# A change to a kernel

A Trainium2 kernel in raw Bass. Each change is traced through the code before it is run; then its result is given, and at the end why.

## The reference

~~~python
import numpy as np
import jax
import jax.numpy as jnp
def _softmax(x, axis=-1):
    return jax.nn.softmax(x, axis=axis)
def _gelu(x):
    return jax.nn.gelu(x, approximate=True)
def _silu(x):
    return jax.nn.silu(x)
def _sigmoid(x):
    return jax.nn.sigmoid(x)
def _layernorm(x, axis=-1, eps=1e-05):
    m = jnp.mean(x, axis=axis, keepdims=True)
    v = jnp.var(x, axis=axis, keepdims=True)
    return (x - m) / jnp.sqrt(v + eps)
def _scatter_add(tgt, idx, src, axis=0):
    return tgt.at[idx].add(src)
def _segment_sum(src, seg, n):
    return jax.ops.segment_sum(src, seg, n)
kernel_name = 'mk_gnn_resnorm_d1_gnn_r8_f0331b'
def setup_inputs(seed: int=0):
    np.random.seed(seed)
    _w = jnp.asarray
    def _rec_inputs():
        import jax
        import jax.numpy as jnp
        _gk = jax.random.key(seed)
        x = -0.0002117 + 1 * jax.random.normal(jax.random.fold_in(_gk, 1), (6250, 512), jnp.float32)
        _s = jax.random.randint(jax.random.fold_in(_gk, 2), (50000,), 0, 6250, jnp.int32)
        _d = jax.random.randint(jax.random.fold_in(_gk, 3), (50000,), 0, 6250, jnp.int32)
        _loop = jnp.arange(6250, dtype=jnp.int32)
        src = jnp.concatenate([_s, _d, _loop])
        dst = jnp.concatenate([_d, _s, _loop])
        _o = jnp.argsort(dst, stable=True)
        src = src[_o]
        dst = dst[_o]
        return (x, src, dst)
    x, src, dst = _rec_inputs()
    def _L0_gnn_setup():
        import jax, jax.numpy as jnp
        import numpy as np
        N, D = (6250, 512)
        E = 50000
        P_POW, M_SCALE, EPS = (2, 2, 1e-10)
        def _layer_norm(x, gamma, beta, eps=1e-05):
            mu = jnp.mean(x, axis=-1, keepdims=True)
            var = jnp.mean(jnp.square(x - mu), axis=-1, keepdims=True)
            return (x - mu) * jax.lax.rsqrt(var + eps) * gamma + beta
        def _former(Q, V):
            Q = jax.nn.relu(_layer_norm(Q, 1.0, 0.0))
            H = jnp.sum(Q, axis=1, keepdims=True) ** P_POW
            m = (jnp.max(H) - jnp.min(H)) * M_SCALE
            H = jnp.pi / (2.0 * m) * H
            cosQ = Q * jnp.cos(H)
            sinQ = Q * jnp.sin(H)
            out = cosQ @ (cosQ.T @ V) + sinQ @ (sinQ.T @ V)
            norm = cosQ @ jnp.sum(cosQ, axis=0)[:, None] + sinQ @ jnp.sum(sinQ, axis=0)[:, None] + EPS
            return out / norm
        def _gcn(x, edge_index, Wg, bg):
            loop = jnp.arange(N, dtype=edge_index.dtype)
            src = jnp.concatenate([edge_index[0], loop])
            dst = jnp.concatenate([edge_index[1], loop])
            deg = jax.ops.segment_sum(jnp.ones_like(src, dtype=x.dtype), dst, num_segments=N)
            dinv = jax.lax.rsqrt(jnp.maximum(deg, 1e-12))
            coef = (dinv[src] * dinv[dst])[:, None]
            xw = x @ Wg
            return jax.ops.segment_sum(xw[src] * coef, dst, num_segments=N) + bg
        key = jax.random.key(seed)
        ks = jax.random.split(key, 10)
        s = 1.0 / np.sqrt(D)
        return {'x': jax.random.normal(ks[0], (N, D), dtype=jnp.float32), 'edge_index': jax.random.randint(ks[1], (2, E), 0, N, dtype=jnp.int64), 'Wq': jax.random.uniform(ks[2], (D, D), jnp.float32, -s, s), 'bq': jax.random.uniform(ks[3], (D,), jnp.float32, -s, s), 'Wv': jax.random.uniform(ks[4], (D, D), jnp.float32, -s, s), 'bv': jax.random.uniform(ks[5], (D,), jnp.float32, -s, s), 'Wg': jax.random.uniform(ks[6], (D, D), jnp.float32, -s, s), 'bg': jax.random.uniform(ks[7], (D,), jnp.float32, -s, s), 'gamma': jnp.ones((D,), jnp.float32), 'beta': jnp.zeros((D,), jnp.float32)}
    _L0_gnn_all = _L0_gnn_setup()
    _L0_gnn_in = {k: v for k, v in _L0_gnn_all.items() if k in ('Wq', 'bq', 'Wv', 'bv', 'Wg', 'bg', 'gamma', 'beta')}
    del _L0_gnn_all
    return {'x': x, 'src': src, 'dst': dst, 'L0_gnn_Wq': _L0_gnn_in['Wq'], 'L0_gnn_bq': _L0_gnn_in['bq'], 'L0_gnn_Wv': _L0_gnn_in['Wv'], 'L0_gnn_bv': _L0_gnn_in['bv'], 'L0_gnn_Wg': _L0_gnn_in['Wg'], 'L0_gnn_bg': _L0_gnn_in['bg'], 'L0_gnn_gamma': _L0_gnn_in['gamma'], 'L0_gnn_beta': _L0_gnn_in['beta']}
def reference(x, src, dst, L0_gnn_Wq, L0_gnn_bq, L0_gnn_Wv, L0_gnn_bv, L0_gnn_Wg, L0_gnn_bg, L0_gnn_gamma, L0_gnn_beta):
    import jax
    import jax.numpy as jnp
    def _L0_gnn_ref(x, edge_index, Wq, bq, Wv, bv, Wg, bg, gamma, beta):
        import jax, jax.numpy as jnp
        import numpy as np
        N, D = (6250, 512)
        E = 50000
        P_POW, M_SCALE, EPS = (2, 2, 1e-10)
        def _layer_norm(x, gamma, beta, eps=1e-05):
            mu = jnp.mean(x, axis=-1, keepdims=True)
            var = jnp.mean(jnp.square(x - mu), axis=-1, keepdims=True)
            return (x - mu) * jax.lax.rsqrt(var + eps) * gamma + beta
        def _former(Q, V):
            Q = jax.nn.relu(_layer_norm(Q, 1.0, 0.0))
            H = jnp.sum(Q, axis=1, keepdims=True) ** P_POW
            m = (jnp.max(H) - jnp.min(H)) * M_SCALE
            H = jnp.pi / (2.0 * m) * H
            cosQ = Q * jnp.cos(H)
            sinQ = Q * jnp.sin(H)
            out = cosQ @ (cosQ.T @ V) + sinQ @ (sinQ.T @ V)
            norm = cosQ @ jnp.sum(cosQ, axis=0)[:, None] + sinQ @ jnp.sum(sinQ, axis=0)[:, None] + EPS
            return out / norm
        def _gcn(x, edge_index, Wg, bg):
            loop = jnp.arange(N, dtype=edge_index.dtype)
            src = jnp.concatenate([edge_index[0], loop])
            dst = jnp.concatenate([edge_index[1], loop])
            deg = jax.ops.segment_sum(jnp.ones_like(src, dtype=x.dtype), dst, num_segments=N)
            dinv = jax.lax.rsqrt(jnp.maximum(deg, 1e-12))
            coef = (dinv[src] * dinv[dst])[:, None]
            xw = x @ Wg
            return jax.ops.segment_sum(xw[src] * coef, dst, num_segments=N) + bg
        Q = jax.nn.relu(x @ Wq + bq)
        V = x @ Wv + bv
        out = _former(Q, V) + _gcn(x, edge_index, Wg, bg) + V
        out = _layer_norm(out, gamma, beta)
        out = jax.nn.relu(out)
        return out
    edge_index = jnp.stack([src, dst])
    x = _layernorm(x + _L0_gnn_ref(x, edge_index, L0_gnn_Wq, L0_gnn_bq, L0_gnn_Wv, L0_gnn_bv, L0_gnn_Wg, L0_gnn_bg, L0_gnn_gamma, L0_gnn_beta), axis=-1)
    return x
_drawn_inputs = setup_inputs
def setup_inputs(seed=0):
    import zlib
    import numpy as np
    out = dict(_drawn_inputs(seed))
    spreads = {'L0_gnn_gamma': (1.0, 0.2), 'L0_gnn_beta': (0.0, 0.1)}
    factors = {}
    for name, (base, spread) in spreads.items():
        noise = np.random.default_rng([zlib.crc32(name.encode()), seed]).standard_normal(out[name].shape)
        drawn = base * np.exp(spread * noise) if base else spread * noise
        out[name] = jnp.asarray(drawn.astype(out[name].dtype))
    for name, factor in factors.items():
        out[name] = (out[name] * factor).astype(out[name].dtype)
    return out
~~~

## The kernel

This version passes the check below. Parts that the changes do not touch are left out, as marked.

~~~python
from contextlib import ExitStack
import numpy as np
import concourse.bass as bass
from concourse import mybir
F32 = mybir.dt.float32
F32R = mybir.dt.float32r
F16 = mybir.dt.float16
BF16 = mybir.dt.bfloat16
I32 = mybir.dt.int32
U32 = mybir.dt.uint32
U16 = mybir.dt.uint16
ALU = mybir.AluOpType
ACT = mybir.ActivationFunctionType
AX = mybir.AxisListType
P = 128
LEAD = 18
# ... lines 17 to 28 left out
def build_layer(nc, x, src, dst, Wq, bq, Wv, bv, Wg, bg, gamma, beta, out):
    N, D = x.shape
    E = src.shape[0]
    B = D // P
    TILES = -(-N // P)
    FULL = N // P
    TAIL = N - FULL * P
    CHUNKS = -(-E // P)
    GROUPS = -(-CHUNKS // P)
    GROUP, STAIRS = 9, 4
    HOTS = GROUP - STAIRS
    HIST_TILES = -(-CHUNKS // (3 * GROUP))
    SCALED = HIST_TILES + 4
    PER_TILE = 18
# ... lines 43 to 49 stand in the diff
    LN_EPS = 1e-5
    NORM_EPS = 1e-10
    FUSED = 12
    QV_TILES = TILES - FUSED
    QV_RING = 3
    STEPS = TILES * PER_TILE
# ... lines 56 to 71 left out
    with ctx:
        def sb(name, shape, dt):
            return ctx.enter_context(nc.sbuf_tensor(name, shape, dt))
# ... lines 75 to 81 left out
        pairs = sb("pairs", [P, PAIRS, PAIR], F32)
# ... lines 83 to 87 left out
        extra_hot = sb("extra_hot", [P, P], BF16)
        extra_index = sb("extra_index", [P, 1], U32)
        extra_dst = sb("extra_dst", [P, 1], F32)
        src_cols = sb("src_cols", [P, COLS], U16)
        dst_cols = sb("dst_cols", [P, COLS], F32)
        index_slots = sb("index_slots", [P, 2 * PER_TILE], U32)
        one_hot = sb("one_hot", [P, HOT, P], BF16)
# ... lines 95 to 101 stand in the diff
        own_scale = sb("own_scale", [P, TILES], F32)
        dst_slots = sb("dst_slots", [P, 2 * PER_TILE], F32)
        zeros_r = sb("zeros_r", [P, P], F32R)
        dinv = sb("dinv", [P, TILES], F32)
        cos_sin = sb("cos_sin", [P, 2 * TILES], F32)
        row_sum = sb("row_sum", [P, TILES], F32)
        schedule = sb("schedule", [1, 3 * TILES], I32)
        stats = sb("stats", [P, 6, 8], F32)
# ... lines 110 to 114 left out
        small = sb("small", [P, 16], F32)
        first_node = sb("first_node", [P, TILES], F32)
# ... lines 117 to 123 stand in the diff
        part = lambda n, w=COLS: nodes[:, n * COLS:n * COLS + w]
        dst_nat = part(0).bitcast(I32)
        src_nat = part(1).bitcast(I32)
        src_f = part(2)
        dst_i = part(3).bitcast(I32)
        mod_i = part(4).bitcast(I32)
        div_i = part(5).bitcast(I32)
        bias_raw = nodes[:, 12 * D:13 * D]
        neg = nodes[:, 40 * D:40 * D + COLS]
        degrees = nodes[:, 42 * D:42 * D + P]
        late = 44 * D
        dst_f = nodes[:, late:late + COLS]
        dst_mod = nodes[:, late + COLS:late + 2 * COLS]
        misc = nodes[:, late + 2 * COLS:late + 2 * COLS + 600]
# ... lines 138 to 145 left out
        stair_edge = combine[:, 0:3 * HIST_TILES * STAIRS]
        dst_div = extra_row[:, :].bitcast(BF16)[:, 0:COLS]
# ... lines 148 to 155 left out
        iota_bf = sb("iota_bf", [P, P], BF16)
        zero_bf = sb("zero_bf", [P, P], BF16)
        UNIT_AT, STAIR_AT = 0, 64
        raws = [nodes[:, (32 + n * B) * D:(32 + (n + 1) * B) * D].rearrange("p (k n) -> p k n", n=D)
                for n in range(3)]
        g_hi, g_lo = (gathered[:, n * B * D:(n + 1) * B * D].rearrange("p (b d) -> p b d", d=D) for n in range(2))
        row_ring = [gathered[:, n * PAIR:(n + 1) * PAIR] for n in range(RING)]
        def halves(row):
            return row[:, 0:D // 2].bitcast(F16), row[:, D // 2:D].bitcast(F16)
        def scale_of(row):
            return row[:, D:D + 1]
        def pairs_until(t):
            return 0 if t < SCALED else min(t - 3, (7 * (t - SCALED + 1)) // 2) if t < TILES else TILES
# ... lines 169 to 180 stand in the diff
            return ap[:, t * w:(t + 1) * w] if isinstance(t, int) else ap[:, bass.ds(t * w, w)]
        def dram_rows(ap, t, r):
            return ap[t * P:t * P + r, :] if isinstance(t, int) else ap[bass.ds(t * P, r), :]
# ... lines 184 to 190 left out
        def column(ap, c):
            return ap[:, c:c + 1] if isinstance(c, int) else ap[:, bass.ds(c, 1)]
# ... lines 193 to 199 stand in the diff
            "g_summed", "g_x_hi", "g_kept", "degrees_kept", "root_taken",
            "gcn_combined", "q_summed", "q_rect", "q_stats", "q_root", "q_scaled",
            "q_kept", "angle_ready", "cos_sin_ready", "m_summed", "m_hi", "moment_ready",
            "moment_hi", "sums_kept", "sums_turned", "cs_rounded", "o_products", "o_hi", "o_norm_ready", "o_stats1", "o_squared1", "o_squared2",
            "o_final", "o_scaled2", "dve_chain", "edges_f", "ident_ready", "raw_split",
            "edges_turned", "edges_kept", "limits_ready", "limits_turned", "ranges_ready",
            "ranges_turned", "schedule_ready", "dst_staged", "bins_used", "bins_ready", "g_x_split",
# ... lines 207 to 224 left out
        def wait_apart(eng, semaphore, value):
            value = eng.to_reg(value) if not isinstance(value, int) else value
            eng.wait_ge(s["setup_done"], 1)
            eng.wait_ge(semaphore, value)
# ... lines 229 to 255 left out
        def in_flight(begin, tiles, q):
            for t in range(tiles):
                if 0 <= q - begin(t) <= DRAIN:
# ... lines 259 to 275 stand in the diff
                    sp.wait_ge(s["degrees_summed"], 1)
                else:
                    sp.wait_ge(s["g_x_turned"], freed(t, 2 if t < WIDE + 2 else 4))
# ... lines 279 to 287 stand in the diff
            sp.dma_start(bias[:, 0, :], row(bq)).then_inc(s["bias_loaded"], 16)
            sp.dma_start(bias[:, 1, :], row(bv)).then_inc(s["bias_loaded"], 16)
            sp.dma_start(bias_raw, row(bg)).then_inc(s["bias_loaded"], 16)
            def xt_view(t):
                return dram_rows(turned_x, t, P).rearrange("p (l d) -> p l d", d=D)
            def xt_store(t):
                sp.wait_ge(s["g_x_split"], done(t))
                both = plain(operands[:, :, :]).rearrange("p (l n) d -> p l n d", l=2)[:, :, t % 4, :]
                sp.dma_start(xt_view(t), both).then_inc(xt_stored[t % 4], 16)
            def table_store(t):
                sp.wait_ge(s["pair_split"], t + 1)
                sp.dma_start(dram_rows(table, t, P), pairs[:, t % PAIRS, :]).then_inc(pair_stored[t % PAIRS], 16)
            def x_load(t, j):
                sp.wait_ge(s["q_summed"], done(nth(FULL - QV_RING + j)) if t < QV_RING else freed(nth(t), QV_RING))
                both = plain(operands[:, :, :]).rearrange("p (l n) d -> p l n d", l=2)[:, :, 1 + j, :]
                sp.dma_start(both, xt_view(t)).then_inc(x_loaded[j], 16)
# ... lines 304 to 314 left out
            for n in range(4):
                sp.wait_ge(xt_stored[n], 16 * len(range(n, QV_TILES, 4)))
# ... lines 317 to 320 left out
            for n in range(PAIRS):
                sp.wait_ge(pair_stored[n], 16 * len(range(n, TILES, PAIRS)))
            def own_load(seq):
                sp.wait_ge(s["own_added"], freed(seq, 1))
                sp.dma_start(own_rows, dram_rows(table, seq, P)).then_inc(s["own_loaded"], 16)
            def combine_load(seq):
                sp.wait_ge(s["combined_stored"], seq * 16)
                sp.dma_start(combine[:, :], dram_rows(values, seq, P)).then_inc(s["combine_loaded"], 16)
            def v_load(g, t):
                sp.wait_ge(s["m_split"], freed(g, 2))
                sp.dma_start(stage[:, g % 2, :], dram_rows(values, t, P)).then_inc(mv_loaded[g % 2], 16)
            def combined_load(n):
                sp.wait_ge(o_stored[n % 4], n // 4 * 16)
                sp.wait_ge(s["combined_stored"], n * 16 + 16)
                sp.dma_start(stage[:, 2 + n % 4, :], dram_rows(combined, n, P)).then_inc(oc_loaded[n % 4], 16)
            def out_x_load(n, r):
                sp.wait_ge(s["o_stats2"], freed(n, 2))
                sp.dma_start(stage[0:r, n % 2, :], dram_rows(x, n, r)).then_inc(ox_loaded[n % 2], 16)
            for q in range(-HEAD, STEPS):
# ... lines 340 to 342 left out
                if q >= 0 and k == 8:
                    sp.wait_ge(v_stored[v_slot(seq)], 16 * (v_stores_before(seq) + 1))
# ... lines 345 to 348 left out
                if q == ANGLES:
                    for t in (FULL - 1, FULL, QV_TILES - 3, QV_TILES - 2, QV_TILES - 1):
                        sp.wait_ge(v_stored[v_slot(t)], 16 * (v_stores_before(t) + 1))
                    sp.wait_ge(s["v_kept"], done(TILES - 1))
                    sp.wait_ge(s["q_biased"], done(TILES - 1))
                    sp.dma_start(bias[:, 1, :], row(bg)).then_inc(s["rows_bias_loaded"], 16)
                    sp.dma_start(bias[:, 0, :], row(gamma)).then_inc(s["rows_bias_loaded"], 16)
# ... lines 356 to 362 left out
                if q == OUT_AT:
                    sp.wait_ge(s["moment_split"], 8)
                    sp.dma_start(bias[:, 1, :], row(beta)).then_inc(s["rows_bias_loaded"], 16)
# ... lines 366 to 369 left out
                        out_x_load(n, rows_of(n))
            for n in range(4):
# ... lines 372 to 379 stand in the diff
            pool.affine_select(out=ident[:, :], in_=ident[:, :], compare_op=ALU.not_equal, fill=1.0, base=0,
                               pattern=[[-1, P]], channel_multiplier=1).then_inc(s["consts_set"], 1)
            pool.iota(node_id[:, :], pattern=[[1, P]], base=0, channel_multiplier=0,
                      allow_small_or_imprecise_dtypes=True)
            pool.iota(iota_bf[:, :], pattern=[[1, P]], base=0, channel_multiplier=0,
                      allow_small_or_imprecise_dtypes=True)
            pool.iota(chunk_id, pattern=[[P, GROUPS]], base=0, channel_multiplier=1,
                      allow_small_or_imprecise_dtypes=True)
            pool.iota(first_node[:, :], pattern=[[P, TILES]], base=0, channel_multiplier=0,
                      allow_small_or_imprecise_dtypes=True)
            pool.memset(zero_bf[:, :], 0.0).then_inc(s["consts_set"], 1)
            pool.sem_inc(s["chunk_indexed"], LEAD)
            pool.sem_inc(s["extra_indexed"], LEAD)
            pool.memset(undo, 0.0).then_inc(s["undo_ready"], 1)
            pool.wait_ge(s["undo_ready"], 1)
            pool.affine_select(out=undo, in_=undo, compare_op=ALU.not_equal, fill=0.5, base=0,
                               pattern=[[-1, P]], channel_multiplier=1).then_inc(s["undo_ready"], 1)
            pool.wait_ge(s["undo_ready"], 2)
            pool.affine_select(out=undo, in_=undo, compare_op=ALU.not_equal, fill=-0.5, base=1,
                               pattern=[[-1, P]], channel_multiplier=1).then_inc(s["undo_ready"], 1)
            pool.wait_ge(s["undo_ready"], 3)
            pool.affine_select(out=undo[:, 0:1], in_=undo[:, 0:1], compare_op=ALU.not_equal, fill=0.5, base=1 - P,
                               pattern=[[-1, 1]], channel_multiplier=1).then_inc(s["undo_ready"], 1)
# ... lines 403 to 407 left out
            def lay_out(seq):
                first = pool.value_load(column(schedule, seq), min_val=0, max_val=CHUNKS - 1)
                surplus = surplus_of(pool, seq)
# ... lines 411 to 418 stand in the diff
            def gather_tile(seq, surplus):
                at = seq % 2 * PER_TILE
                pool.wait_ge(s["chunk_indexed"], done(seq))
                following = None
                for k in range(PER_TILE):
# ... lines 424 to 427 left out
                    pool.indirect_dma_start(
                        out=plain(row_ring[k % RING]), out_offset=None, in_=table,
                        in_offset=bass.IndirectOffsetOnAxis(ap=index_slots[:, at + k:at + k + 1], axis=0)
                    ).then_inc(landed[k % RING], 16)
                with pool.If(surplus > 0):
                    first, end = surplus_range(pool, seq)
# ... lines 434 to 440 stand in the diff
                        pool.indirect_dma_start(
                            out=extra_row[:, :], out_offset=None, in_=table,
                            in_offset=bass.IndirectOffsetOnAxis(ap=extra_index[:, :], axis=0)
# ... lines 444 to 450 left out
        def _(act):
            for name in ("g_x_hi", "g_kept", "stairs_ready", "q_rect", "q_root",
                         "q_kept", "m_hi", "o_hi", "o_root1", "o_root2", "o_scaled2"):
                act.sem_inc(s[name], LEAD)
# ... lines 455 to 460 stand in the diff
                x_hi = operands[:, t % 4, :].rearrange("p (b c) -> p b c", c=P)[:, :, 0:r]
                act.wait_ge(s["g_x_turned"], done(t))
# ... lines 463 to 471 left out
            def square(n):
                act.wait_ge(s["g_kept"], done(n))
                act.wait_ge(s["squared"], n)
                act.activation(squares_out, tile_of(nodes, n), ACT.Square, accum_out=column(row_square, n))\
                    .then_inc(s["squared"], 1)
            def pair_hi(n):
                act.wait_ge(s["factors_ready"], factors_for(n))
                act.wait_ge(pair_stored[n % PAIRS], n // PAIRS * 16)
                act.activation(halves(pairs[:, n % PAIRS, :])[0], tile_of(nodes, n), ACT.Copy,
                               scale=column(row_factor, n)).then_inc(s["pair_hi"], 1)
            def stairs(b):
# ... lines 483 to 486 left out
                last.then_inc(s["stairs_ready"], 1)
# ... lines 488 to 498 left out
            def q_normalise(t):
                q, st = q_tile(t), stats[:, nth(t) % 3, :]
                act.wait_ge(s["q_scaled"], done(nth(t)))
                act.activation(q, q, ACT.Relu, scale=st[:, 3:4], bias=st[:, 4:5],
                               accum_out=column(row_sum, t)).then_inc(s["q_kept"], 1)
            def beside_g(u):
                if QV_TILES <= u - 1 < TILES:
                    v_store(u - 1)
                    q_rectify(u - 1)
                if QV_TILES <= u - 2 < TILES:
                    q_root(u - 2)
                if QV_TILES <= u - 3 < TILES:
                    q_normalise(u - 3)
            g_step(0, 0, P)
            g_step(1, 1, P)
            for t in range(0, TILES):
                if t == 0:
                    act.wait_ge(s["columns_ready"], 1)
# ... lines 517 to 527 left out
                if t == 12:
                    act.wait_ge(s["bias_summed"], 1)
# ... lines 530 to 532 left out
                if t == 36:
                    act.wait_ge(s["raw_split"], 1 + 2 * B)
# ... lines 535 to 548 left out
            def store_combined(seq):
                act.wait_ge(s["gcn_combined"], done(seq))
                act.dma_start(dram_rows(combined, seq, P), combine[:, 0:D]).then_inc(s["combined_stored"], 16)
# ... lines 552 to 564 left out
            def o_round(n, slot):
                act.wait_ge(s["o_turned"], done(n))
# ... lines 567 to 623 left out
        def _(dve):
            def linked(name, item, count):
                step = [0]
                def link(ins, apart=False):
                    step[0] += 1
                    ins.then_inc(s[name], 1)
                    if apart:
                        wait_apart(dve, s[name], item * count + step[0])
                    else:
                        dve.wait_ge(s[name], item * count + step[0])
                return link
            link = linked("dve_chain", 0, 0)
            for name in ("g_x_split", "bins_ready", "own_added", "gcn_combined",
                         "v_kept", "q_biased", "q_stats", "q_scaled", "m_split", "o_split", "o_norm_ready",
                         "o_stats1", "o_stats2", "o_final", "chunk_hot"):
# ... lines 639 to 673 stand in the diff
            down = lambda ap: ap.unsqueeze(2).to_broadcast(wide)
            def factors(a, b):
                square, scale, factor = row_square[:, a:b], row_scale[:, a:b], row_factor[:, a:b]
                dve.wait_ge(s["squared"], b)
                link(dve.tensor_tensor(square, square, dinv[:, a:b], ALU.mult))
                link(dve.tensor_tensor(square, square, dinv[:, a:b], ALU.mult))
                link(dve.tensor_scalar(scale.bitcast(I32), square.bitcast(I32), 24, 23,
# ... lines 681 to 683 left out
                dve.tensor_tensor(own_scale[:, a:b], scale, dinv[:, a:b], ALU.mult)
                dve.tensor_tensor(factor, factor, dinv[:, a:b], ALU.mult).then_inc(s["factors_ready"], 1)
            def pair_split(n):
                pair = pairs[:, n % PAIRS, :]
                hi, lo = halves(pair)
                dve.wait_ge(s["pair_hi"], n + 1)
# ... lines 690 to 695 stand in the diff
                if 3 <= t < 3 + 4 * B and t % 2:
                    n, b = 1 + (t - 3) // (2 * B), (t - 3) // 2 % B
                    dve.wait_ge(s["raw_rounded"], n + 1)
                    dve.tensor_tensor(weights[:, 2 * n - 1, b, :], raws[n][:, b, :], plain(weights[:, 2 * n - 2, b, :]),
                                      ALU.subtract).then_inc(s["raw_split"], 1)
                if t == HIST_TILES:
                    dve.wait_ge(s["degrees_summed"], 1)
                    dve.tensor_copy(degrees, banks[5][:, 0:P]).then_inc(s["degrees_flat"], 1)
                if t == HIST_TILES + 1:
                    dve.wait_ge(s["degrees_turned"], 1)
                    dve.tensor_scalar(dinv[:, :], banks[6][:, 0:TILES], 1.0, 1e-12, ALU.add, ALU.max)                        .then_inc(s["degrees_kept"], 1)
# ... lines 707 to 747 left out
                if t == 41:
                    link(dve.tensor_tensor(col[0:TILES, 1:2], col[0:TILES, 1:2], col[0:TILES, 2:3], ALU.max))
                    dve.tensor_tensor(col[0:TILES, 3:4], col[0:TILES, 1:2], col[0:TILES, 2:3], ALU.subtract)                        .then_inc(s["ranges_ready"], 1)
# ... lines 751 to 753 left out
                if t == 45:
                    dve.wait_ge(s["schedule_ready"], 1)
                    dve.sem_inc(s["setup_done"], 1)
# ... lines 757 to 766 left out
            def g_split(t, n, r):
# ... lines 768 to 771 left out
                dve.tensor_tensor(x_lo, turned, plain(x_hi), ALU.subtract).then_inc(s["g_x_split"], 1)
            def v_keep(t):
# ... lines 774 to 776 left out
                dve.tensor_tensor(stage[:, 3 + slot, :], banks[2 + t % QV_RING if t < QV_TILES else 5][:, :], bias[:, 1, :],
                                  ALU.add).then_inc(s["v_kept"], 1)
            def q_bias(t):
                dve.wait_ge(s["q_summed"], done(nth(t)))
                dve.tensor_tensor(q_tile(t), banks[5 + t % QV_RING if t < QV_TILES else 0][:, :], bias[:, 0, :],
                                  ALU.add).then_inc(s["q_biased"], 1)
# ... lines 783 to 788 left out
            def q_factors(t):
                st = stats[:, nth(t) % 3, :]
                link = linked("factors_linked", nth(t), 1)
                dve.wait_ge(s["q_root"], done(nth(t)))
# ... lines 793 to 802 stand in the diff
                    q_factors(u - 3)
            g_split(0, 0, P)
            g_split(1, 1, P)
# ... lines 806 to 811 stand in the diff
                    bins(3 * t + 1)
                    bins(3 * t + 2)
                beside_g(t)
                between_tiles(t)
            for n in range(pairs_until(TILES - 2), pairs_until(TILES - 1)):
                pair_split(n)
            for group in FACTOR_GROUPS:
                if group[2] == TILES:
# ... lines 820 to 842 stand in the diff
                dve.wait_ge(s["combine_loaded"], seq * 16 + 16)
                dve.wait_ge(s["own_loaded"], seq * 16 + 16)
                link = linked("own_linked", seq, 1)
                hi, lo = halves(own_rows)
                link(dve.scalar_tensor_tensor(combine[:, :], hi, column(own_scale, seq), combine[:, :],
                                              ALU.mult, ALU.add))
                dve.scalar_tensor_tensor(combine[:, :], lo, column(own_scale, seq), combine[:, :],
                                         ALU.mult, ALU.add).then_inc(s["own_added"], 1)
            def extra_chunks(seq, surplus):
                with dve.If(surplus > 0):
                    with dve.Fori(0, surplus):
# ... lines 854 to 860 stand in the diff
                dve.wait_ge(s["own_added"], done(seq))
                dve.wait_ge(s["gcn_summed"], done(seq))
                dve.scalar_tensor_tensor(combine[:, :], gcn_banks[seq % 2][:, :], column(dinv, seq), combine[:, :],
                                         ALU.mult, ALU.add).then_inc(s["gcn_combined"], 1)
# ... lines 865 to 867 left out
            def spread_extremes():
# ... lines 869 to 873 left out
                dve.tensor_scalar(small[:, 1:2], small[:, 1:2], -1.0, None, ALU.mult).then_inc(s["spread_step"], 1)
            def scale_angles():
# ... lines 876 to 881 left out
                dve.tensor_scalar(small[0:1, 6:7], small[0:1, 5:6], PI, None, ALU.mult).then_inc(s["spread_step"], 1)
            def reduce_angles():
# ... lines 884 to 893 left out
                dve.tensor_scalar(pair[:, :, 0], turns, -1.0, HALF_PI, ALU.mult, ALU.add).then_inc(s["angle_ready"], 1)
            def split_angles():
                dve.wait_ge(s["cs_rounded"], 1)
                dve.tensor_tensor(both_parts[:, :], ident[0:4, 0:2], ident[0:4, 2:4], ALU.add)
                dve.tensor_tensor(cs[:, :, 2:4], pair, plain(cs[:, :, 0:2]), ALU.subtract).then_inc(s["cs_split"], 1)
            def m_split(sweep, t):
# ... lines 900 to 905 left out
                dve.scalar_tensor_tensor(v_lo, stage[:, slot, :], column(cos_sin, t * 2 + sweep),
                                         plain(v_hi), ALU.mult, ALU.subtract).then_inc(s["m_split"], 1)
            def moments(sweep):
# ... lines 909 to 918 left out
                else:
                    dve.wait_ge(s["moment_split"], 4)
                for b in range(B):
                    at = 2 * b + sweep
                    dve.scalar_tensor_tensor(stage[:, 2 + b, :], bias[:, 1, :], moment_sums[:, at:at + 1],
                                             banks[3 + b][:, :], ALU.mult, ALU.add).then_inc(s["moment_ready"], 1)
                for b in range(B):
                    dve.wait_ge(s["moment_hi"], 4 * sweep + b + 1)
                    dve.tensor_tensor(weights[:, 2 * sweep + 1, b, :], stage[:, 2 + b, :],
                                      plain(weights[:, 2 * sweep, b, :]), ALU.subtract)\
                        .then_inc(s["moment_split"], 1)
            def o_split(n, slot):
                dve.wait_ge(s["o_hi"], done(n))
                dve.tensor_tensor(operands[:, 2 * slot + 1, :], turned_banks[slot][:, :],
                                  plain(operands[:, 2 * slot, :]), ALU.subtract).then_inc(s["o_split"], 1)
            def o_norm(n, slot):
# ... lines 935 to 943 left out
                dve.tensor_scalar(st[:, 4:6], pair, st[:, 7:8], None, ALU.mult).then_inc(s["o_norm_ready"], 1)
# ... lines 945 to 1038 left out
        def _(pe):
            for name in ("g_x_turned", "g_summed", "bins_used", "chunk_summed", "gcn_summed",
                         "v_summed", "q_summed", "m_summed", "o_turned", "o_normed", "o_products"):
                pe.sem_inc(s[name], LEAD)
            pe.sem_inc(s["extra_summed"], LEAD)
            extras_done = pe.alloc_register("pe_extras")
            pe.reg_mov(extras_done, 0)
            def products(out_ap, pairs, start, stop):
                for n, ((a_hi, a_lo), (b_hi, b_lo)) in enumerate(pairs):
                    pe.matmul(out_ap, a_hi, b_hi, start=start and n == 0, stop=False, skip_group_check=True)
                    pe.matmul(out_ap, a_hi, b_lo, start=False, stop=False, skip_group_check=True)
                    last = pe.matmul(out_ap, a_lo, b_hi, start=False, stop=stop and n == len(pairs) - 1,
# ... lines 1051 to 1065 stand in the diff
                    pe.matmul(banks[6][:, 0:TILES], ident[:, :], degrees[:, UNIT_AT:UNIT_AT + TILES],
                              start=True, stop=False, skip_group_check=True)
                    pe.matmul(banks[6][:, 0:TILES], undo, degrees[:, STAIR_AT:STAIR_AT + TILES],
                              start=False, stop=True, skip_group_check=True).then_inc(s["degrees_turned"], 1)
                if t == 37:
                    pe.wait_ge(s["limits_ready"], 1)
                    pe.matmul(banks[6][0:TILES, 0:P], lim_lo, ident[:, :], start=True, stop=True)
# ... lines 1073 to 1090 left out
            def bins(b):
                half = b % 2
                pe.wait_ge(s["bins_ready"], done(b))
                pe.wait_ge(s["stairs_ready"], done(b))
# ... lines 1095 to 1107 left out
            def qv_beside_g(t):
                if t == QV_TILES:
                    pe.wait_ge(s["raw_split"], 1 + 2 * B)
# ... lines 1111 to 1116 left out
            def g_tile(t, n, r):
# ... lines 1118 to 1127 left out
                if t < HIST_TILES:
                    bins(3 * t + 1)
                    bins(3 * t + 2)
                if t == HIST_TILES - 1:
                    pe.matmul(banks[5][:, 0:P], zero_bf[:, :], zero_bf[:, :], start=False, stop=True,
                              skip_group_check=True).then_inc(s["degrees_summed"], 1)
                between_tiles(t)
# ... lines 1135 to 1141 stand in the diff
                g_tile(t, t % 2, rows_of(t))
            def chunk(seq, k):
# ... lines 1144 to 1147 left out
                pe.matmul(gcn_banks[seq % 2][:, :], one_hot[:, k % HOT, :], hi, start=k == 0, stop=False,
# ... lines 1149 to 1151 left out
            def end_tile(seq, surplus):
                with pe.If(surplus > 0):
                    with pe.Fori(0, surplus):
                        had = pe.snap(extras_done)
                        pe.wait_ge(s["extra_ready"], had + 1)
# ... lines 1157 to 1236 left out
            def o_turn(n, slot):
                pe.wait_ge(s["o_split"], freed(n, 2))
                pe.wait_ge(s["o_norm_ready"], freed(n, 2))
                turn(turned_banks[slot], q_tile(n), P).then_inc(s["o_turned"], 1)
# ... lines 1241 to 1321 left out
~~~

## The check

Each version is built for the chip and then run in the instruction-level simulator with its race detector on. The run must end, and the outputs must be finite and agree with the reference within bounds. A version can fail by a data race, a semaphore race, a deadlock, NaN or inf, wrong values, a read of memory that it has not written, or a refusal by the build. The simulator fills memory that was never written with NaN and refuses most reads of bytes that still belong to an earlier tile. The race detector takes semaphore waits and drains, with what follows from them, as order. Queue order serves between TensorE's matmuls and transposes, except in the row-tile case below; on another engine it does not order a compute instruction's write after an earlier compute instruction's read, whatever the distance. It also counts as data races, when nothing orders them, two engines on one PSUM bank and 32-partition quadrant, reads included; two matmuls from different row tiles of one tiling mode into one bank and quadrant; and two Pool instructions in which different Q7 cores both read or both write the same 16 partitions, the cores being counted from each operand's start partition. A wait on an engine's compute instruction covers its earlier compute instructions. Most reads of SBUF or PSUM bytes last written under another tensor's name are refused, padding included.

## Change 1, to the kernel above

~~~diff
--- before.py
+++ after.py
@@ -43,7 +43,7 @@
     RING = 9
     HOT = 6
     PAIRS = 4
-    EARLY_SQUARES = 16
+    EARLY_SQUARES = 8
     AHEAD = 12
     LAY_OUT = 11
     COLS = GROUPS * P
@@ -95,7 +95,7 @@
         ident = sb("ident", [P, P], F32)
         ident_r = sb("ident_r", [P, P], F32R)
         node_id = sb("node_id", [P, P], F32)
-        tile_nodes = sb("tile_nodes", [P, 2, P], F32)
+        squares_out = sb("squares_out", [P, D], BF16)[:, :]
         row_square = sb("row_square", [P, TILES], F32)
         row_scale = sb("row_scale", [P, TILES], F32)
         row_factor = sb("row_factor", [P, TILES], F32)
@@ -117,7 +117,7 @@
         ones = sb("ones", [1, P], F32)
         banks = [bank(f"bank{n}") for n in range(8)]
         gcn_banks = banks[0:2]
-        edge_banks = banks[6], banks[7], banks[0], banks[4]
+        edge_banks = banks[6], banks[7], banks[0], banks[6]
         sum_rows = stage[0:4, 2, :]
         turned_banks = banks[2], banks[7]
         ln_eps = small[:, 15:16]
@@ -169,12 +169,11 @@
         def squares_until(t):
             if t < HIST_TILES:
                 return min(t + 1, EARLY_SQUARES)
-            return min(t + 1, EARLY_SQUARES + 2 * (t - HIST_TILES + 1))
-        FACTOR_GROUPS = [(0, 16, SCALED - 1), (16, 22, SCALED), (22, 28, SCALED + 3), (28, 34, SCALED + 6),
+            return min(t + 1, EARLY_SQUARES + 3 * (t - HIST_TILES + 1))
+        FACTOR_GROUPS = [(0, 14, SCALED - 1), (14, 22, SCALED + 1), (22, 28, SCALED + 3), (28, 34, SCALED + 6),
                          (34, 40, SCALED + 9), (40, 45, SCALED + 11), (45, TILES, TILES)]
         def factors_for(n):
             return 1 + sum(n >= b for a, b, t in FACTOR_GROUPS)
-        squares_out = tile_nodes[:, :, :].rearrange("p a n -> p (a n)").bitcast(BF16)
         def plain(ap):
             return ap.bitcast(F32)
         def tile_of(ap, t, w=D):
@@ -193,7 +192,7 @@
         s = {}
         for name in (
             "setup_done", "pads_set", "dst_loaded", "src_loaded", "bias_loaded", "g_x_turned",
-            "pair_hi", "pair_split", "factors_ready", "squared", "tile_ids", "own_added", "own_linked", "own_loaded", "combined_stored",
+            "pair_hi", "pair_split", "factors_ready", "squared", "own_added", "own_linked", "own_loaded", "combined_stored",
             "combine_loaded", "m_split", "v_kept", "q_biased", "rows_bias_loaded",
             "moment_split", "o_turned", "consts_set", "columns_ready", "undo_ready", "stairs_ready", "bias_summed", "degrees_flat", "degrees_turned", "chunk_indexed", "extra_indexed",
             "chunk_summed", "extra_landed", "extra_summed", "raw_rounded",
@@ -259,17 +258,20 @@
                     yield t, q - begin(t)
         @block.sync
         def _(sp):
+            whole, left = (GROUPS - 1) * P, E // P - (GROUPS - 1) * P
+            def edge_views(nat):
+                return nat.rearrange("p (g e) -> p g e", e=P)
+            def full_groups(ap, nat, arrived):
+                sp.dma_start(edge_views(nat)[:, 0:GROUPS - 1, :],
+                             ap[0:whole * P].rearrange("(g p e) -> p g e", p=P, e=P)).then_inc(arrived, 16)
+            def last_group(ap, nat, arrived):
+                sp.dma_start(edge_views(nat)[0:left, GROUPS - 1, :],
+                             ap[whole * P:(whole + left) * P].rearrange("(p e) -> p e", e=P)).then_inc(arrived, 16)
+                sp.dma_start(edge_views(nat)[left:left + 1, GROUPS - 1, 0:E - E // P * P],
+                             ap[E // P * P:E].rearrange("(p e) -> p e", p=1)).then_inc(arrived, 16)
+            full_groups(dst, dst_nat, s["dst_loaded"])
             sp.wait_ge(s["pads_set"], 1)
-            for ap, nat, arrived in ((dst, dst_nat, s["dst_loaded"]), (src, src_nat, s["src_loaded"])):
-                view = nat.rearrange("p (g e) -> p g e", e=P)
-                whole = (GROUPS - 1) * P
-                left = E // P - whole
-                sp.dma_start(view[:, 0:GROUPS - 1, :],
-                             ap[0:whole * P].rearrange("(g p e) -> p g e", p=P, e=P)).then_inc(arrived, 16)
-                sp.dma_start(view[0:left, GROUPS - 1, :],
-                             ap[whole * P:(whole + left) * P].rearrange("(p e) -> p e", e=P)).then_inc(arrived, 16)
-                sp.dma_start(view[left:left + 1, GROUPS - 1, 0:E - E // P * P],
-                             ap[E // P * P:E].rearrange("(p e) -> p e", p=1)).then_inc(arrived, 16)
+            last_group(dst, dst_nat, s["dst_loaded"])
             def g_load(t):
                 r, n = rows_of(t), x_slot(t)
                 if t in (WIDE + 2, WIDE + 3):
@@ -279,9 +281,10 @@
                 sp.dma_start(stage[0:r, n, :], dram_rows(x, t, r)).then_inc(g_x_loaded[n], 16)
             def raw_load(raw, weight, arrived):
                 sp.dma_start(raw, weight.rearrange("(k p) n -> p k n", p=P)).then_inc(s[arrived], 16)
-            raw_load(raws[0], Wg, "g_raw_loaded")
             g_load(0)
             g_load(1)
+            full_groups(src, src_nat, s["src_loaded"])
+            last_group(src, src_nat, s["src_loaded"])
             raw_load(raws[1], Wq, "q_raw_loaded")
             raw_load(raws[2], Wv, "v_raw_loaded")
             row = lambda v: v.rearrange("(a n) -> a n", a=1).to_broadcast([P, D])
@@ -372,8 +375,9 @@
                 sp.wait_ge(o_stored[n], 16 * len(range(n, TILES, 4)))
         @block.gpsimd
         def _(pool):
-            pool.memset(dst_nat, -1)
-            pool.memset(src_nat, 0).then_inc(s["pads_set"], 1)
+            whole = (GROUPS - 1) * P
+            pool.memset(dst_nat[:, whole:COLS], -1)
+            pool.memset(src_nat[:, whole:COLS], 0).then_inc(s["pads_set"], 1)
             pool.memset(nodes[:, FULL * D:], 0.0)
             pool.memset(ident[:, :], 0.0).then_inc(s["consts_set"], 1)
             pool.wait_ge(s["consts_set"], 1)
@@ -411,8 +415,8 @@
                 at = seq % 2 * PER_TILE
                 if seq >= 2:
                     pool.wait_ge(s["chunk_hot"], done(chunk_number(seq - 2, PER_TILE - 1)))
-                pool.tensor_copy(dst_slots[:, at:at + PER_TILE], dst_cols[:, bass.ds(first, PER_TILE)])\
-                    .then_inc(s["dst_staged"], 1)
+                pool.tensor_scalar(dst_slots[:, at:at + PER_TILE], dst_cols[:, bass.ds(first, PER_TILE)], float(seq * P),
+                                   None, ALU.subtract).then_inc(s["dst_staged"], 1)
                 pool.tensor_copy(index_slots[:, at:at + PER_TILE], src_cols[:, bass.ds(first, PER_TILE)])\
                     .then_inc(s["chunk_indexed"], 1)
                 return surplus
@@ -434,7 +438,7 @@
                     with pool.Fori(first + PER_TILE, end) as c:
                         had = pool.snap(extras_done)
                         wait_apart(pool, s["extra_summed"], had + LEAD)
-                        pool.tensor_copy(extra_dst[:, :], column(dst_cols, c))
+                        pool.tensor_scalar(extra_dst[:, :], column(dst_cols, c), float(seq * P), None, ALU.subtract)
                         pool.tensor_copy(extra_index[:, :], column(src_cols, c))\
                             .then_inc(s["extra_indexed"], 1)
                         wait_apart(pool, s["extra_indexed"], had + (1 + LEAD))
@@ -455,6 +459,7 @@
             def round_weight(n, name, hi):
                 act.wait_ge(s[name], 16)
                 act.copy(hi, raws[n]).then_inc(s["raw_rounded"], 1)
+            act.dma_start(raws[0], Wg.rearrange("(k p) n -> p k n", p=P)).then_inc(s["g_raw_loaded"], 16)
             round_weight(0, "g_raw_loaded", g_hi)
             def g_step(t, n, r):
                 turned = banks[1 + n][:, :].rearrange("p (b c) -> p b c", c=P)[:, :, 0:r]
@@ -639,35 +644,32 @@
                 dve.sem_inc(s[name], LEAD)
             extras_done = dve.alloc_register("dve_extras")
             dve.reg_mov(extras_done, 0)
-            dve.wait_ge(s["consts_set"], 3)
-            dve.wait_ge(s["dst_loaded"], 48)
-            dve.wait_ge(s["src_loaded"], 48)
-            dve.tensor_copy(dst_f, dst_nat).then_inc(s["edges_f"], 1)
-            dve.tensor_copy(src_f, src_nat).then_inc(s["edges_f"], 1)
-            dve.tensor_copy(ident_r[:, :], ident[:, :]).then_inc(s["ident_ready"], 1)
             dve.memset(plain(zeros_r[:, :]), 0.0).then_inc(s["ident_ready"], 1)
             dve.memset(ln_eps, LN_EPS)
             dve.memset(ones[:, :], 1.0).then_inc(s["ident_ready"], 1)
-            for n, ap in enumerate((dst_cols, src_cols)):
+            dve.memset(row_sum[:, :], 0.0)
+            dve.wait_ge(s["consts_set"], 3)
+            dve.tensor_copy(ident_r[:, :], ident[:, :]).then_inc(s["ident_ready"], 1)
+            dve.wait_ge(s["dst_loaded"], 48)
+            dve.tensor_copy(dst_f, dst_nat).then_inc(s["edges_f"], 1)
+            dve.wait_ge(s["raw_rounded"], 1)
+            dve.tensor_tensor(g_lo, raws[0], plain(g_hi), ALU.subtract).then_inc(s["raw_split"], 1)
+            def keep_columns(n, ap):
                 dve.wait_ge(s["edges_turned"], 2 * n + 1)
                 dve.tensor_copy(ap[:, 0:B * P], edge_banks[2 * n][:, :]).then_inc(s["edges_kept"], 1)
                 dve.wait_ge(s["edges_turned"], 2 * n + 2)
                 dve.tensor_copy(ap[:, B * P:COLS], edge_banks[2 * n + 1][:, 0:COLS - B * P]).then_inc(s["edges_kept"], 1)
-                if n == 0:
-                    dve.wait_ge(s["edges_kept"], 2)
-                    link(dve.tensor_copy(dst_i, dst_cols[:, :]))
-                    link(dve.tensor_scalar(mod_i, dst_i, P - 1, None, ALU.bitwise_and))
-                    link(dve.tensor_scalar(div_i, dst_i, 7, None, ALU.arith_shift_right))
-                    link(dve.tensor_copy(dst_mod, mod_i))
-                    link(dve.tensor_copy(dst_div, div_i))
-                    link(dve.tensor_scalar(stair_edge.rearrange("p (b c) -> p b c", c=STAIRS),
-                                           dst_mod[:, 0:3 * HIST_TILES * GROUP]
-                                           .rearrange("p (b c) -> p b c", c=GROUP)[:, :, HOTS:GROUP],
-                                           -1.0, 0.5, ALU.mult, ALU.add))
-            dve.wait_ge(s["edges_kept"], 4)
-            dve.memset(row_sum[:, :], 0.0).then_inc(s["columns_ready"], 1)
-            dve.wait_ge(s["raw_rounded"], 1)
-            dve.tensor_tensor(g_lo, raws[0], plain(g_hi), ALU.subtract).then_inc(s["raw_split"], 1)
+            keep_columns(0, dst_cols)
+            dve.wait_ge(s["edges_kept"], 2)
+            link(dve.tensor_copy(dst_i, dst_cols[:, :]))
+            link(dve.tensor_scalar(mod_i, dst_i, P - 1, None, ALU.bitwise_and))
+            link(dve.tensor_scalar(div_i, dst_i, 7, None, ALU.arith_shift_right))
+            link(dve.tensor_copy(dst_mod, mod_i))
+            link(dve.tensor_copy(dst_div, div_i))
+            dve.tensor_scalar(stair_edge.rearrange("p (b c) -> p b c", c=STAIRS),
+                              dst_mod[:, 0:3 * HIST_TILES * GROUP].rearrange("p (b c) -> p b c", c=GROUP)[:, :, HOTS:GROUP],
+                              -1.0, 0.5, ALU.mult, ALU.add).then_inc(s["columns_ready"], 1)
+            dve.wait_ge(s["columns_ready"], 1)
             nat = dst_f.rearrange("p (g e) -> p g e", e=P)
             wide = [P, TILES, GROUPS]
             across = lambda ap: ap.unsqueeze(1).to_broadcast(wide)
@@ -690,6 +692,11 @@
                 dve.scalar_tensor_tensor(lo, tile_of(nodes, n), column(row_factor, n), hi, ALU.mult, ALU.subtract)
                 dve.tensor_copy(scale_of(pair), column(row_scale, n)).then_inc(s["pair_split"], 1)
             def between_tiles(t):
+                if t == 6:
+                    dve.wait_ge(s["src_loaded"], 48)
+                    dve.tensor_copy(src_f, src_nat).then_inc(s["edges_f"], 1)
+                if t == 8:
+                    keep_columns(1, src_cols)
                 if t == 1:
                     dve.wait_ge(s["bias_loaded"], 48)
                     dve.tensor_tensor(bias[:, 1, :], bias[:, 1, :], bias_raw, ALU.add).then_inc(s["bias_summed"], 1)
@@ -793,10 +800,11 @@
                 link(dve.reciprocal(st[:, 3:4], st[:, 2:3]))
                 dve.scalar_tensor_tensor(st[:, 4:5], st[:, 0:1], -1.0, st[:, 3:4],
                                          ALU.mult, ALU.mult).then_inc(s["q_scaled"], 1)
-            def beside_g(u):
+            def keep_beside_g(u):
                 if QV_TILES <= u - 1 < TILES:
                     v_keep(u - 1)
                     q_bias(u - 1)
+            def beside_g(u):
                 if QV_TILES <= u - 2 < TILES:
                     q_variance(u - 2)
                 if QV_TILES <= u - 3 < TILES:
@@ -806,6 +814,7 @@
             for t in range(0, TILES):
                 if t < HIST_TILES:
                     bins(3 * t)
+                keep_beside_g(t)
                 if t + 2 < TILES:
                     g_split(t + 2, t % 2, rows_of(t + 2))
                 if t < HIST_TILES:
@@ -820,23 +829,17 @@
                     factors(*group[0:2])
             for n in range(pairs_until(TILES - 1), TILES):
                 pair_split(n)
+            keep_beside_g(TILES)
             for u in (TILES, TILES + 1, TILES + 2):
                 beside_g(u)
-            def number_nodes(seq):
-                dve.tensor_scalar(tile_nodes[:, seq % 2, :], node_id[:, :], float(seq * P), None, ALU.add)\
-                    .then_inc(s["tile_ids"], 1)
-            number_nodes(0)
             def chunk(seq, k):
                 n = chunk_number(seq, k)
                 row = plain(row_ring[k % RING])
                 if k == 0:
                     dve.wait_ge(s["dst_staged"], seq + 1)
-                    dve.wait_ge(s["tile_ids"], seq + 1)
-                if k == PER_TILE - 1 and seq + 1 < TILES:
-                    number_nodes(seq + 1)
                 dve.wait_ge(landed[k % RING], seq * (16 * PER_TILE // RING) + 16 * (k // RING + 1))
                 dve.wait_ge(s["chunk_summed"], freed(n, HOT))
-                dve.tensor_scalar(one_hot[:, k % HOT, :], tile_nodes[:, seq % 2, :],
+                dve.tensor_scalar(one_hot[:, k % HOT, :], iota_bf[:, :],
                                   column(dst_slots, seq % 2 * PER_TILE + k), scale_of(row), ALU.is_equal, ALU.mult)\
                     .then_inc(s["chunk_hot"], 1)
             def add_own(seq):
@@ -854,7 +857,7 @@
                         had = dve.snap(extras_done)
                         dve.wait_ge(s["extra_summed"], had + LEAD)
                         dve.wait_ge(s["extra_landed"], had * 16 + 16)
-                        dve.tensor_scalar(extra_hot[:, :], tile_nodes[:, seq % 2, :], extra_dst[:, 0:1],
+                        dve.tensor_scalar(extra_hot[:, :], iota_bf[:, :], extra_dst[:, 0:1],
                                           scale_of(extra_row), ALU.is_equal, ALU.mult).then_inc(s["extra_ready"], 1)
                         dve.reg_add(extras_done, extras_done, 1)
             def combine_tile(seq):
@@ -1051,15 +1054,19 @@
                                      skip_group_check=True)
                 return last
             pe.wait_ge(s["consts_set"], 3)
-            pe.wait_ge(s["edges_f"], 2)
-            for n, source in enumerate((dst_f, src_f)):
+            pe.wait_ge(s["edges_f"], 1)
+            def turn_edges(n, source):
                 for g in range(GROUPS):
                     last = pe.transpose(edge_banks[2 * n + g // B][:, g % B * P:(g % B + 1) * P],
                                         source[:, g * P:(g + 1) * P], ident[:, :])
                     if g in (B - 1, GROUPS - 1):
                         last.then_inc(s["edges_turned"], 1)
+            turn_edges(0, dst_f)
             pe.wait_ge(s["ident_ready"], 3)
             def between_tiles(t):
+                if t == 7:
+                    pe.wait_ge(s["edges_f"], 2)
+                    turn_edges(1, src_f)
                 if t == HIST_TILES + 1:
                     pe.wait_ge(s["degrees_flat"], 1)
                     pe.wait_ge(s["undo_ready"], 4)
@@ -1135,7 +1142,7 @@
             g_turn(0)
             g_turn(1)
             pe.wait_ge(s["raw_split"], 1)
-            pe.wait_ge(s["edges_kept"], 4)
+            pe.wait_ge(s["edges_kept"], 2)
             pe.matmul(banks[5][:, 0:P], zero_bf[:, :], zero_bf[:, :], start=True, stop=False,
                       skip_group_check=True)
             for t in range(0, TILES):
~~~

### Trace

1. Inventory, in the diff's order.
 - `EARLY_SQUARES` goes from 16 to 8, later squares come three per tile, and `FACTOR_GROUPS` boundaries shift.
 - `tile_nodes` and `tile_ids` go; `squares_out` becomes its own BF16 tensor.
 - `edge_banks[3]` goes from bank 4 to bank 6.
 - Sync: the dst full groups start before `pads_set`; src loads move after `g_load(1)`; the Wg load moves to the scalar queue.
 - Pool: pad memsets cover only the last group; `dst_slots` and `extra_dst` subtract `seq * P`.
 - Vector: dst is converted and turned first; src conversion moves to `between_tiles(6)`, src columns to `between_tiles(8)`; `columns_ready` follows `stair_edge`; `keep_beside_g` is split off; one-hots use `iota_bf`.
 - PE: waits for `edges_f` 1 and `edges_kept` 2; src is turned at `t == 7`.

2. Sizes. E = 2*50000 + 6250 = 106250, CHUNKS = 831, GROUPS = 7, COLS = 896, TILES = 49, HIST_TILES = 31, SCALED = 35, QV_TILES = 37, D = 512.

3. Pads. Now `whole` = 768, so the memsets cover columns 768 to 895 of `dst_nat` and `src_nat`. `full_groups` writes groups 0 to 5, columns 0 to 767, which no memset touches. Can the early dst DMA collide with the memset? No, the columns are disjoint. `last_group(dst, ...)` comes after `sp.wait_ge(s["pads_set"], 1)`, the second memset's increment, and that wait covers the first memset too. The src loads are later on the same sequencer, after the same wait. `left` = 830 - 768 = 62; rows 0 to 61 plus 10 elements of row 62 are loaded, and the rest stays padded. Three DMAs of 16 give the 48 that is awaited.

4. Squares and factors. At t = 34, `squares_until` gives min(35, 8 + 12) = 20, at least 14. At t = 36 it gives 26 against 22; at 38, 32 against 28; at 41, 41 against 34; at 44, 45 against 40; at 46, 47 against 45. No group waits for a square scheduled later than its tile. `squares_out` is [128, 512] BF16, matching a D-wide tile, and successive writes wait on `squared` at n.

5. One-hots. Is `iota_bf` written before the vector engine reads it? The pool's `iota(iota_bf...)` precedes the `zero_bf` memset that takes `consts_set` to 3, and the vector engine waits for 3. Values 0 to 127 are exact in bf16. `dst - seq*P` equals the column exactly where dst equals the former `tile_nodes` value, and the pad of -1 never matches. `seq` was already used as `float(seq * P)`, so it is a Python integer. `dst_staged` is awaited per tile, and the waits on `tile_ids` left with its increments. The extra path writes `extra_dst` before the `extra_index` increment, as before.

6. Transposes. The src part 2 goes to bank 6 at t = 7. Bank 6 also held dst part 1; its reader increments `edges_kept` to 1, and PE waits for 2 before its main loop, so that reuse is ordered. `edges_turned` counts 1 and 2 for dst, 3 and 4 for src. Bank 6 is next written at t = 32 for `degrees_turned`, after `degrees_flat`, which the vector engine issues at t = 31, later than `keep_columns(1)` at t = 8. The remaining bank users of the G loop are partly left out, so bank 0 at t = 7 rests on unseen lines.

7. Lifetime of the src staging. `src_nat` is `part(1)`, columns 896 to 1791 of `nodes`, and `src_f` is `part(2)`, columns 1792 to 2687. Neither definition is in the diff. Who else writes those columns? `tile_of` slices `ap[:, t * w:(t + 1) * w]`, so node tile 1 is 512 to 1023, tile 2 is 1024 to 1535, tile 3 is 1536 to 2047, tile 4 is 2048 to 2559, and tile 5 is 2560 to 3071. `square(n)` waits `g_kept` done(n) and reads `tile_of(nodes, n)`, so the product of tile n lands there. `g_kept` is led by the scalar engine, which is its producer. The wait `if t == 12: act.wait_ge(s["bias_summed"], 1)` guards `bias_raw` in tile 12, which fits tile t being written near step t.

8. What held those writes back before? At t = 0 the scalar engine waits `columns_ready`. Formerly its increment followed `edges_kept` 4, after both src copies and all transposes. PE also waited for `edges_kept` 4. Now `columns_ready` comes after `stair_edge`, which depends on dst alone, and PE waits for `edges_kept` 2. So both gates open with src not yet read, possibly not yet loaded.

9. First trips. For dst the early release is sound: `dst_nat`, `dst_i`, `mod_i` and `div_i` are finished before `columns_ready`. For src:
 - The sync queue issues `full_groups(src, ...)` and `last_group(src, ...)` after `g_load(1)`. Issue order is not completion order; the Trainium skill says that placing two DMAs on the same queue is not a substitute for waiting on the first one's completion semaphore.
 - The only printed wait on `src_loaded` is the vector engine's at t = 6.
 - The scalar engine keeps tile 1 (columns 512 to 1023, overlapping `src_nat` 896 to 1023), then tiles 2 and 3, with no `src_loaded` wait in the printed chain.
 The printed lines therefore show no order between the src DMA's write and the scalar write of node tiles 1 to 3.

10. Could the vector engine's t = 6 position pass order backwards to scalar? Tiles 1 and 2 must be kept to let the pipeline advance: PE's tiles pass through few banks, and the vector engine at t = 6 has already done `g_split(8)`, which waits `g_x_hi` for tile 8. Nothing at t = 1 or 2 can wait for an event of t = 6 without stalling the G loop. Thus the vector copy `tensor_copy(src_f, src_nat)` reads columns where node products have been stored, and writes columns 1792 to 2687, part of tiles 3 to 5, alongside scalar writes and `square` reads of those tiles. Lines 517 to 527 of the scalar loop are left out, but a wait there on src's consumption before tile 1 would make the loop wait for itself.

11. Consequence if a schedule got through: `src_cols` would hold converted float bits in place of indices, and node tiles 3 to 5 would be damaged. That would give wrong gathers as well. The unordered accesses come first under the detector.

12. Remaining places. Wg on the scalar queue fills `raws[0]` at tile 32 onward and `round_weight` waits 16. `g_lo` still waits `raw_rounded`. `keep_beside_g` runs once for each u up to TILES, so u - 1 = 48 is kept; u = 50 and 51 would do nothing for it. `src_cols` is first needed by the pool after `setup_done` at t = 45.

13. Weighing. The forecast is a data race on `nodes`: the src DMA and the vector copy at t = 6 against the scalar engine's node tiles 1 to 5, since `columns_ready` and `edges_kept` no longer cover src. Wrong indices rank second, being met only if the race were not reported.

Verdict before the run: it fails with a data race (chance of passing: 5 in 100).

### Result

The version produced NaN or inf.

~~~text
NonfiniteError: pairs has 32768 nonfinite elements, 50%
~~~

## Trying a fix

Steps 7 to 11 found the fault. The 32768 elements, 50%, fit 256 of 512 columns on 128 partitions: `src_f` covers the second half of node tile 3 with product bits read as integers, likely overflowing F16. Staging needs tiles kept after `turn_edges(1, src_f)`.

~~~diff
--- before.py
+++ after.py
@@ -124,9 +124,9 @@
         part = lambda n, w=COLS: nodes[:, n * COLS:n * COLS + w]
         dst_nat = part(0).bitcast(I32)
-        src_nat = part(1).bitcast(I32)
-        src_f = part(2)
+        src_nat = part(5).bitcast(I32)
+        src_f = part(5)
         dst_i = part(3).bitcast(I32)
         mod_i = part(4).bitcast(I32)
-        div_i = part(5).bitcast(I32)
+        div_i = part(2).bitcast(I32)
         bias_raw = nodes[:, 12 * D:13 * D]
         neg = nodes[:, 40 * D:40 * D + COLS]
~~~

Columns 4480 to 5375 lie in tiles 8 to 10, whose products follow PE's src transposes at t = 7; `div_i` is finished before `columns_ready`. No new space is used. The conversion now runs in place, element on element of four bytes. The left-out bank users of the G loop and a second hidden fault of the change are the remaining risks, smaller than the chance of passing. Chance of passing: 77 in 100.

The patched version passed the check.

The pass bears out the overlap as the cause. The route through `row_factor` to overflow stays likely, since its lines are left out, and the patched version was not run on a chip. The patch cures the fault: staging moves to columns that node tiles fill later, no wait is added, and late src loading stays. It gives up only separate buffers for integers and floats. That the store of a node tile waits for its product on PE rests on left-out lines; the columns it fills are inferred from `square`, which reads `tile_of(nodes, n)` after `g_kept`. No single hunk was tested alone.

## Why change 1 failed

The deciding rule comes from the code: two slices of `nodes` may share columns only if each value is used for the last time before, or in place by, the instruction that overwrites it. In the original kernel, `columns_ready` and PE's wait for `edges_kept` 4 put src staging before the node tiles. The change moved the staging's use and kept its columns. A chip would be harmed too: no printed wait keeps the late copy off live node rows.

The trace in hindsight. Steps 7 to 10 found the right overlap. Step 11 went wrong: it predicted that "The unordered accesses come first under the detector". It also stopped at wrong gathers and damaged tiles without following the values into `pair_hi`. The float bits of ordinary products read as int32 are about 1e9 in magnitude, and `halves(pairs[:, n % PAIRS, :])[0]` is F16, so infinity was reachable from the printed lines.

Step 10 set the vector copy "alongside" the scalar writes without order. Its own observation, that `g_split(8)` is already done, points the other way: the early tiles are probably finished by then. The copy then overwrites them on schedule, whether or not any pair is unordered.

In the failing version the src DMA against the store of tile 1 shows no printed order, but the run did not report a race. The verdict rested on one; step 13 put the indices second and named no nonfinite result. The patched version moves the staging off tiles 1 to 5, so both overlaps are gone there.

To carry over. When a staged input's use is moved later, list which tiles reuse its columns and by when. If they come first, carry the clobbered bits through each dtype conversion to the first narrow output before choosing between race, wrong values and overflow.
